# Mixture phase: a slower expert-step schedule over the shared-FFN slots, and a new placement of the closing residual steps

A Trainium2 kernel in raw Bass, reviewed for correctness before it was run.

## The reference

~~~python
import numpy as np
import jax
import jax.numpy as jnp
def _softmax(x, axis=-1):
    return jax.nn.softmax(x, axis=axis)
def _gelu(x):
    return jax.nn.gelu(x, approximate=True)
def _silu(x):
    return jax.nn.silu(x)
def _sigmoid(x):
    return jax.nn.sigmoid(x)
def _layernorm(x, axis=-1, eps=1e-05):
    m = jnp.mean(x, axis=axis, keepdims=True)
    v = jnp.var(x, axis=axis, keepdims=True)
    return (x - m) / jnp.sqrt(v + eps)
def _scatter_add(tgt, idx, src, axis=0):
    return tgt.at[idx].add(src)
def _segment_sum(src, seg, n):
    return jax.ops.segment_sum(src, seg, n)
kernel_name = 'mk_macaron_d2_jaxref_r8_7617b0'
def setup_inputs(seed: int=0):
    np.random.seed(seed)
    _w = jnp.asarray
    def _L0_attn_setup():
        import jax, jax.numpy as jnp
        import numpy as np
        import math
        B, T, DIM, NH = (2, 256, 256, 16)
        HD = DIM // NH
        def rotate_half(x):
            h = x.shape[-1] // 2
            return jnp.concatenate([-x[..., h:], x[..., :h]], axis=-1)
        def rope_tables(t_len, rot_dim, base=10000.0, dtype=jnp.float32):
            inv_freq = 1.0 / base ** (jnp.arange(0, rot_dim, 2, dtype=dtype) / rot_dim)
            t = jnp.arange(t_len, dtype=dtype)
            ang = jnp.einsum('i,j->ij', t, inv_freq)
            return (jnp.sin(ang), jnp.cos(ang))
        def apply_rope(q, k, sin, cos):
            h = q.shape[-1] // 2
            q1, q2 = (q[..., :h], q[..., h:])
            k1, k2 = (k[..., :h], k[..., h:])
            sin = sin[None, None]
            cos = cos[None, None]
            q1r = q1 * cos + rotate_half(q1) * sin
            k1r = k1 * cos + rotate_half(k1) * sin
            return (jnp.concatenate([q1r, q2], axis=-1), jnp.concatenate([k1r, k2], axis=-1))
        key = jax.random.key(seed)
        ks = jax.random.split(key, 5)
        s = 1.0 / math.sqrt(DIM)
        return {'x': jax.random.normal(ks[0], (B, T, DIM), jnp.float32), 'wq': jax.random.normal(ks[1], (DIM, DIM), jnp.float32) * s, 'wk': jax.random.normal(ks[2], (DIM, DIM), jnp.float32) * s, 'wv': jax.random.normal(ks[3], (DIM, DIM), jnp.float32) * s, 'wo': jax.random.normal(ks[4], (DIM, DIM), jnp.float32) * s}
    _L0_attn_in = _L0_attn_setup()
    def _L0_ffn_setup():
        import jax, jax.numpy as jnp
        import numpy as np
        DIM = 256
        HID = 704
        ZERO_POINT = 128.0
        def _qlinear(x, wq, scale):
            W = (wq.astype(jnp.float32) - ZERO_POINT) * scale[:, None]
            return jnp.einsum('bsd,hd->bsh', x, W)
        key = jax.random.key(seed)
        ks = jax.random.split(key, 7)
        B, S = (4, 256)
        sg = jax.random.uniform(ks[1], (HID,)) * (0.02 / np.sqrt(DIM)) + 0.0001
        su = jax.random.uniform(ks[3], (HID,)) * (0.02 / np.sqrt(DIM)) + 0.0001
        sd = jax.random.uniform(ks[5], (DIM,)) * (0.02 / np.sqrt(HID)) + 0.0001
        return {'x': jax.random.normal(ks[0], (B, S, DIM), dtype=jnp.float32), 'wq_gate': jax.random.randint(ks[2], (HID, DIM), 0, 32, dtype=jnp.int32), 's_gate': sg, 'wq_up': jax.random.randint(ks[4], (HID, DIM), 0, 32, dtype=jnp.int32), 's_up': su, 'wq_down': jax.random.randint(ks[6], (DIM, HID), 0, 32, dtype=jnp.int32), 's_down': sd}
    _L0_ffn_in = _L0_ffn_setup()
    def _L1_attn_setup():
        import jax, jax.numpy as jnp
        import numpy as np
        import math
        N_EMBD = 256
        N_HEADS = 16
        HEAD_DIM = N_EMBD // N_HEADS
        CTX = 256
        def alibi_bias(seq_len: int, n_heads: int) -> jnp.ndarray:
            i = jnp.arange(seq_len)[:, None]
            j = jnp.arange(seq_len)[None, :]
            pos = jnp.where(j <= i, (j - i).astype(jnp.float32), 0.0)
            slopes = 2.0 ** (-8.0 / jnp.arange(1, n_heads + 1, dtype=jnp.float32))
            return slopes[:, None, None] * pos[None, :, :]
        def causal_mask(seq_len: int) -> jnp.ndarray:
            i = jnp.arange(seq_len)[:, None]
            j = jnp.arange(seq_len)[None, :]
            return jnp.where(j > i, -jnp.inf, 0.0).astype(jnp.float32)
        key = jax.random.key(seed)
        k_x, k_qkv, k_o = jax.random.split(key, 3)
        scale = 1.0 / math.sqrt(N_EMBD)
        x = jax.random.normal(k_x, (2, CTX, N_EMBD), dtype=jnp.float32)
        W_qkv = jax.random.normal(k_qkv, (N_EMBD, 3 * N_EMBD), dtype=jnp.float32) * scale
        W_o = jax.random.normal(k_o, (N_EMBD, N_EMBD), dtype=jnp.float32) * scale
        return {'x': x, 'W_qkv': W_qkv, 'W_o': W_o}
    _L1_attn_in = _L1_attn_setup()
    def _L1_ffn_setup():
        import jax, jax.numpy as jnp
        import numpy as np
        B, S, H = (2, 256, 256)
        E, K, F = (32, 4, 176)
        FS = 704
        EPS = 1e-06
        CAP = 128
        key = jax.random.key(seed)
        ks = jax.random.split(key, 10)
        s = 0.02
        return {'hidden_states': jax.random.normal(ks[0], (B, S, H), jnp.float32), 'w_norm': 1.0 + 0.02 * jax.random.normal(ks[1], (H,), jnp.float32), 'w_router': s * jax.random.normal(ks[2], (H, E), jnp.float32), 'w_gate': s * jax.random.normal(ks[3], (E, H, F), jnp.float32), 'w_up': s * jax.random.normal(ks[4], (E, H, F), jnp.float32), 'w_down': s * jax.random.normal(ks[5], (E, F, H), jnp.float32), 'sw_gate': s * jax.random.normal(ks[6], (H, FS), jnp.float32), 'sw_up': s * jax.random.normal(ks[7], (H, FS), jnp.float32), 'sw_down': s * jax.random.normal(ks[8], (FS, H), jnp.float32), 'w_shared_gate': s * jax.random.normal(ks[9], (H, 1), jnp.float32)}
    _L1_ffn_in = _L1_ffn_setup()
    _d = {'L0_attn_x': _L0_attn_in['x'], 'L0_attn_wq': _L0_attn_in['wq'], 'L0_attn_wk': _L0_attn_in['wk'], 'L0_attn_wv': _L0_attn_in['wv'], 'L0_attn_wo': _L0_attn_in['wo'], 'L0_ffn_wq_gate': _L0_ffn_in['wq_gate'], 'L0_ffn_s_gate': _L0_ffn_in['s_gate'], 'L0_ffn_wq_up': _L0_ffn_in['wq_up'], 'L0_ffn_s_up': _L0_ffn_in['s_up'], 'L0_ffn_wq_down': _L0_ffn_in['wq_down'], 'L0_ffn_s_down': _L0_ffn_in['s_down'], 'L1_attn_W_qkv': _L1_attn_in['W_qkv'], 'L1_attn_W_o': _L1_attn_in['W_o'], 'L1_ffn_w_norm': _L1_ffn_in['w_norm'], 'L1_ffn_w_router': _L1_ffn_in['w_router'], 'L1_ffn_w_gate': _L1_ffn_in['w_gate'], 'L1_ffn_w_up': _L1_ffn_in['w_up'], 'L1_ffn_w_down': _L1_ffn_in['w_down'], 'L1_ffn_sw_gate': _L1_ffn_in['sw_gate'], 'L1_ffn_sw_up': _L1_ffn_in['sw_up'], 'L1_ffn_sw_down': _L1_ffn_in['sw_down'], 'L1_ffn_w_shared_gate': _L1_ffn_in['w_shared_gate']}
    _x0 = _d['L0_attn_x']
    _d['L0_attn_x'] = jax.random.normal(jax.random.fold_in(jax.random.key(seed), 1), (4, 1024, 256), dtype=_x0.dtype)
    del _x0
    return _d
def reference(L0_attn_x, L0_attn_wq, L0_attn_wk, L0_attn_wv, L0_attn_wo, L0_ffn_wq_gate, L0_ffn_s_gate, L0_ffn_wq_up, L0_ffn_s_up, L0_ffn_wq_down, L0_ffn_s_down, L1_attn_W_qkv, L1_attn_W_o, L1_ffn_w_norm, L1_ffn_w_router, L1_ffn_w_gate, L1_ffn_w_up, L1_ffn_w_down, L1_ffn_sw_gate, L1_ffn_sw_up, L1_ffn_sw_down, L1_ffn_w_shared_gate):
    def _L0_attn_ref(x, wq, wk, wv, wo):
        import jax, jax.numpy as jnp
        import numpy as np
        import math
        B, T, DIM, NH = (2, 256, 256, 16)
        HD = DIM // NH
        def rotate_half(x):
            h = x.shape[-1] // 2
            return jnp.concatenate([-x[..., h:], x[..., :h]], axis=-1)
        def rope_tables(t_len, rot_dim, base=10000.0, dtype=jnp.float32):
            inv_freq = 1.0 / base ** (jnp.arange(0, rot_dim, 2, dtype=dtype) / rot_dim)
            t = jnp.arange(t_len, dtype=dtype)
            ang = jnp.einsum('i,j->ij', t, inv_freq)
            return (jnp.sin(ang), jnp.cos(ang))
        def apply_rope(q, k, sin, cos):
            h = q.shape[-1] // 2
            q1, q2 = (q[..., :h], q[..., h:])
            k1, k2 = (k[..., :h], k[..., h:])
            sin = sin[None, None]
            cos = cos[None, None]
            q1r = q1 * cos + rotate_half(q1) * sin
            k1r = k1 * cos + rotate_half(k1) * sin
            return (jnp.concatenate([q1r, q2], axis=-1), jnp.concatenate([k1r, k2], axis=-1))
        b, t, c = x.shape
        def proj(w):
            return (x @ w.T).reshape(b, t, NH, HD).transpose(0, 2, 1, 3)
        q, k, v = (proj(wq), proj(wk), proj(wv))
        sin, cos = rope_tables(t, HD, dtype=x.dtype)
        q, k = apply_rope(q, k, sin, cos)
        att = jnp.einsum('bhqd,bhkd->bhqk', q, k) * (1.0 / math.sqrt(HD))
        att = jax.nn.softmax(att, axis=-1)
        y = jnp.einsum('bhqk,bhkd->bhqd', att, v)
        y = y.transpose(0, 2, 1, 3).reshape(b, t, c)
        return y @ wo.T
    def _L0_ffn_ref(x, wq_gate, s_gate, wq_up, s_up, wq_down, s_down):
        import jax, jax.numpy as jnp
        import numpy as np
        DIM = 256
        HID = 704
        ZERO_POINT = 128.0
        def _qlinear(x, wq, scale):
            W = (wq.astype(jnp.float32) - ZERO_POINT) * scale[:, None]
            return jnp.einsum('bsd,hd->bsh', x, W)
        gate = _qlinear(x, wq_gate, s_gate)
        gate = jax.nn.silu(gate)
        up = _qlinear(x, wq_up, s_up)
        return _qlinear(gate * up, wq_down, s_down)
    def _L1_attn_ref(x, W_qkv, W_o):
        import jax, jax.numpy as jnp
        import numpy as np
        import math
        N_EMBD = 256
        N_HEADS = 16
        HEAD_DIM = N_EMBD // N_HEADS
        CTX = 256
        def alibi_bias(seq_len: int, n_heads: int) -> jnp.ndarray:
            i = jnp.arange(seq_len)[:, None]
            j = jnp.arange(seq_len)[None, :]
            pos = jnp.where(j <= i, (j - i).astype(jnp.float32), 0.0)
            slopes = 2.0 ** (-8.0 / jnp.arange(1, n_heads + 1, dtype=jnp.float32))
            return slopes[:, None, None] * pos[None, :, :]
        def causal_mask(seq_len: int) -> jnp.ndarray:
            i = jnp.arange(seq_len)[:, None]
            j = jnp.arange(seq_len)[None, :]
            return jnp.where(j > i, -jnp.inf, 0.0).astype(jnp.float32)
        bsz, seq_len, n_embd = x.shape
        qkv = jnp.einsum('bsd,de->bse', x, W_qkv)
        q, k, v = jnp.split(qkv, 3, axis=-1)
        def to_heads(t):
            return t.reshape(bsz, seq_len, N_HEADS, HEAD_DIM).transpose(0, 2, 1, 3)
        q, k, v = (to_heads(q), to_heads(k), to_heads(v))
        attn = jnp.einsum('bhqd,bhkd->bhqk', q, k) / math.sqrt(HEAD_DIM)
        attn = attn + alibi_bias(seq_len, N_HEADS)[None] + causal_mask(seq_len)[None, None]
        attn = jax.nn.softmax(attn, axis=-1)
        y = jnp.einsum('bhqk,bhkd->bhqd', attn, v)
        y = y.transpose(0, 2, 1, 3).reshape(bsz, seq_len, n_embd)
        return jnp.einsum('bsd,de->bse', y, W_o)
    def _L1_ffn_ref(hidden_states, w_norm, w_router, w_gate, w_up, w_down, sw_gate, sw_up, sw_down, w_shared_gate):
        import jax, jax.numpy as jnp
        import numpy as np
        B, S, H = (2, 256, 256)
        E, K, F = (32, 4, 176)
        FS = 704
        EPS = 1e-06
        CAP = 128
        inp = hidden_states
        xf = inp.astype(jnp.float32)
        var = jnp.mean(xf * xf, axis=-1, keepdims=True)
        x = (w_norm * (xf * jax.lax.rsqrt(var + EPS))).astype(inp.dtype)
        Bq, Sq, Hq = x.shape
        x = x.reshape(-1, Hq)
        T = Bq * Sq
        logits = x @ w_router
        probs = jax.nn.softmax(logits.astype(jnp.float32), axis=-1)
        w_topk, sel = jax.lax.top_k(probs, K)
        w_topk = w_topk.astype(x.dtype)
        flat_e = sel.reshape(-1)
        order = jnp.argsort(flat_e)
        sorted_e = flat_e[order]
        counts = jnp.zeros((E,), jnp.int32).at[flat_e].add(1)
        starts = jnp.cumsum(counts) - counts
        pos = jnp.arange(T * K) - starts[sorted_e]
        tok = order // K
        valid = pos < CAP
        dest = jnp.where(valid, pos, CAP)
        buf = jnp.zeros((E, CAP + 1, Hq), x.dtype).at[sorted_e, dest].set(x[tok])
        buf = buf[:, :CAP]
        g = jnp.einsum('ech,ehf->ecf', buf, w_gate)
        u = jnp.einsum('ech,ehf->ecf', buf, w_up)
        y = jnp.einsum('ecf,efh->ech', jax.nn.silu(g) * u, w_down)
        wv = w_topk.reshape(-1)[order] * valid.astype(x.dtype)
        gath = y[sorted_e, jnp.minimum(pos, CAP - 1)]
        out = jnp.zeros((T, Hq), x.dtype).at[tok].add(gath * wv[:, None])
        sh = jax.nn.silu(x @ sw_gate) * (x @ sw_up) @ sw_down
        sh = jax.nn.sigmoid(x @ w_shared_gate) * sh
        out = out + sh
        return inp + out.reshape(Bq, Sq, Hq)
    x = L0_attn_x
    x = x + 0.5 * _L0_ffn_ref(_layernorm(x, axis=-1), L0_ffn_wq_gate, L0_ffn_s_gate, L0_ffn_wq_up, L0_ffn_s_up, L0_ffn_wq_down, L0_ffn_s_down)
    x = x + _L0_attn_ref(_layernorm(x, axis=-1), L0_attn_wq, L0_attn_wk, L0_attn_wv, L0_attn_wo)
    x = x + 0.5 * _L0_ffn_ref(_layernorm(x, axis=-1), L0_ffn_wq_gate, L0_ffn_s_gate, L0_ffn_wq_up, L0_ffn_s_up, L0_ffn_wq_down, L0_ffn_s_down)
    x = x + 0.5 * _L1_ffn_ref(_layernorm(x, axis=-1), L1_ffn_w_norm, L1_ffn_w_router, L1_ffn_w_gate, L1_ffn_w_up, L1_ffn_w_down, L1_ffn_sw_gate, L1_ffn_sw_up, L1_ffn_sw_down, L1_ffn_w_shared_gate)
    x = x + _L1_attn_ref(_layernorm(x, axis=-1), L1_attn_W_qkv, L1_attn_W_o)
    x = x + 0.5 * _L1_ffn_ref(_layernorm(x, axis=-1), L1_ffn_w_norm, L1_ffn_w_router, L1_ffn_w_gate, L1_ffn_w_up, L1_ffn_w_down, L1_ffn_sw_gate, L1_ffn_sw_up, L1_ffn_sw_down, L1_ffn_w_shared_gate)
    return x
_drawn_inputs = setup_inputs
def setup_inputs(seed=0):
    import zlib
    import numpy as np
    out = dict(_drawn_inputs(seed))
    spreads = {}
    factors = {'L0_ffn_s_gate': 8.0,
     'L0_ffn_s_up': 8.0,
     'L0_ffn_s_down': 8.0,
     'L1_ffn_w_norm': 8.0,
     'L1_ffn_w_router': 8.0,
     'L1_ffn_w_gate': 8.0,
     'L1_ffn_w_up': 8.0,
     'L1_ffn_w_down': 8.0,
     'L1_ffn_sw_gate': 7.286,
     'L1_ffn_sw_up': 7.197,
     'L1_ffn_sw_down': 7.182,
     'L1_ffn_w_shared_gate': 8.0}
    for name, (base, spread) in spreads.items():
        noise = np.random.default_rng([zlib.crc32(name.encode()), seed]).standard_normal(out[name].shape)
        drawn = base * np.exp(spread * noise) if base else spread * noise
        out[name] = jnp.asarray(drawn.astype(out[name].dtype))
    for name, factor in factors.items():
        out[name] = (out[name] * factor).astype(out[name].dtype)
    return out
~~~

## The kernel before

This version passed the check below.

Parts that the change does not touch are left out, as marked.

~~~python
import itertools
from contextlib import ExitStack
import concourse.bass as bass
from concourse import mybir
import numpy as np
F32 = mybir.dt.float32
BF16 = mybir.dt.bfloat16
F16 = mybir.dt.float16
I32 = mybir.dt.int32
U32 = mybir.dt.uint32
ALU = mybir.AluOpType
ACT = mybir.ActivationFunctionType
AX = mybir.AxisListType
P = 128
B, T, D = 4, 1024, 256
NTOK = B * T
NT = NTOK // P
TPB = T // P
KC = D // P
NH, HD = 16, 16
FF = 704
FB = -(-FF // P)
NE, TOPK, CAP, EF = 32, 4, 128, 176
EH = EF // 2
DEEP = 4
CT = 4
NCH = NT // CT
CW = CT * P
SUMS = 16
TRASH = P
ZERO_POINT = 128.0
LN_EPS, RMS_EPS = 1e-5, 1e-6
NEG = -1e30
VW = 32
ROPE = HD // 2
LIFT = 1024.0
HLIFT = 2.0 ** -16
START = 1
CONST = {}
# ... lines 40 to 44 left out
NCONST = _at
NKEPT = CONST["spare"][1]
def hid(j):
    return min(P, FF - j * P)
def constants():
    c = np.zeros((P, NCONST), np.float32)
# ... lines 51 to 58 left out
    put("expert", np.tile(np.arange(NE), (P, 1)))
    token = p[:, None] + P * np.arange(NT)[None, :]
    put("iota", np.tile(np.arange(P), (P, 1)))
# ... lines 62 to 66 left out
    for _ in range(3):
        part = (rest.view(np.uint32) & np.uint32(0xFFFF0000)).view(np.float32)
        parts.append(part)
        rest = rest - part
    rows = np.ones((P, NH, T), np.float32)
    rows[0:6] = np.stack(parts + parts, 0)[:, :, None]
    rows[6:9] = np.repeat(P * (np.arange(TPB) - TPB // 2), P)
    rows[9:12] = np.tile(p, TPB)
# ... lines 75 to 83 left out
    put("turns", np.tile(turns, (P // HD, 1, 1)))
    return c
class Core:
    def __init__(self, nc, ctx, dram):
        self.nc, self.dram, self.sems = nc, dram, []
        def sb(name, shape, dt=F32):
            return ctx.enter_context(nc.sbuf_tensor(name, shape, dt))
# ... lines 91 to 96 left out
    def first_weights(self, ctx):
        self.cgT = ctx.enter_context(self.nc.sbuf_tensor("cgT", [P, KC, FF], F16))
        self.cuT = ctx.enter_context(self.nc.sbuf_tensor("cuT", [P, KC, FF], F16))
        self.cdT = ctx.enter_context(self.nc.sbuf_tensor("cdT", [P, FB, D], F16))
        self.hscale = ctx.enter_context(self.nc.sbuf_tensor("hscale", [P, FB, 2], F32))
        self.oscale = ctx.enter_context(self.nc.sbuf_tensor("oscale", [P, D], F32))
        self.wqkvT = ctx.enter_context(self.nc.sbuf_tensor("wqkvT", [P, KC, 3 * D], F32))
        self.woT = ctx.enter_context(self.nc.sbuf_tensor("woT", [P, KC, D], F32))
    def second_weights(self, ctx):
        self.wgT = ctx.enter_context(self.nc.sbuf_tensor("wgT", [P, KC, FF], F32))
        self.wuT = ctx.enter_context(self.nc.sbuf_tensor("wuT", [P, KC, FF], F32))
        self.wdT = ctx.enter_context(self.nc.sbuf_tensor("wdT", [P, FB, D], F32))
# ... lines 109 to 115 left out
def scope(core, ctx):
    nc = core.nc
    def sb(name, shape, dt=F32):
        return ctx.enter_context(nc.sbuf_tensor(name, shape, dt))
    def ps(name, shape, dt=F32):
        return ctx.enter_context(nc.psum_tensor(name, shape, dt))
    def sem(name, start=START):
        semaphore = nc.alloc_semaphore(name=name)
        if start:
            nc.sync.sem_inc(semaphore, start)
        core.sems.append(semaphore)
        return semaphore
    return sb, ps, sem
def prepare_phase(core):
    nc, dram = core.nc, core.dram
    with ExitStack() as ctx:
# ... lines 132 to 152 left out
        for q, (src, dst) in enumerate(((fg, core.cgT), (fu, core.cuT))):
            for kc in range(KC):
                for j in range(FB):
                    jobs.append((src[0:hid(j), j, kc * P:(kc + 1) * P], hid(j), P,
                                 dst[:, kc, j * P:j * P + hid(j)]))
        for j in range(FB):
            for kc in range(KC):
                jobs.append((fd[:, kc, j * P:j * P + hid(j)], P, hid(j), core.cdT[0:hid(j), j, kc * P:(kc + 1) * P]))
        nq = len(jobs)
        for w in range(4):
            dst = core.wqkvT if w < 3 else core.woT
            off = w * D if w < 3 else 0
            for kc in range(KC):
                for m in range(KC):
                    jobs.append((wn[:, w, m, kc * P:(kc + 1) * P], P, P,
                                 dst[:, kc, off + m * P:off + (m + 1) * P]))
        assert len(jobs) % 4 == 0
        nc.all_engine_barrier()
        with nc.Block() as block:
# ... lines 172 to 192 left out
            def _(act):
                for b in range(B):
                    act.dma_start(core.x[:, b * TPB:(b + 1) * TPB, :],
                                  dram["L0_attn_x"][b].rearrange("(i p) d -> p i d", p=P)).then_inc(x_in[b], 16)
                for n in range(1, len(jobs) // 4, 2):
                    act.wait_ge(turned, START + n + 1)
                    for i in range(4):
# ... lines 200 to 203 left out
            def _(dve):
# ... lines 205 to 217 left out
                for k in range(KC):
                    nc.vector.tensor_scalar(fd[:, k, :], qd[:, k, :], ZERO_POINT, None, ALU.subtract).then_inc(deq, 1)
                for n in range(0, len(jobs) // 4, 2):
                    dve.wait_ge(turned, START + n + 1)
                    for i in range(4):
# ... lines 223 to 232 left out
                dve.wait_ge(scaled, START + 3)
                nc.vector.tensor_reduce(ends[:, 0:1], prod[:], AX.X, ALU.max)
                nc.vector.tensor_reduce(ends[:, 1:2], prod[:], AX.X, ALU.min).then_inc(scaled, 1)
                dve.wait_ge(scaled, START + 4)
                nc.vector.scalar_tensor_tensor(out=top[:], in0=ends[:, 1:2], scalar=-1.0, in1=ends[:, 0:1],
                                               op0=ALU.mult, op1=ALU.max).then_inc(scaled, 1)
                dve.wait_ge(scaled, START + 5)
                nc.vector.tensor_scalar(top[:], top[:], 1e-30, None, ALU.max).then_inc(scaled, 1)
                dve.wait_ge(scaled, START + 6)
                nc.vector.reciprocal(inv[:], top[:]).then_inc(scaled, 1)
# ... lines 243 to 250 left out
            def _(pe):
                pe.wait_ge(c_in, START + 16)
                for n in range(len(jobs) // 4):
                    if 4 * n < nq:
                        pe.wait_ge(deq, START + 2 * FB + KC)
# ... lines 256 to 264 left out
def ffn0_phase(core, tag):
    nc = core.nc
    with ExitStack() as ctx:
# ... lines 268 to 295 left out
        with nc.Block() as block:
# ... lines 297 to 304 left out
            def _(pe):
# ... lines 306 to 327 left out
                def down_proj(c, s, i):
                    if i == 0:
                        pe.wait_ge(hl_ready, START + c * FB + FB)
                    pe.wait_ge(out_s, START + c * CT + max(i - 1, 0))
                    for j in range(FB):
                        r = hid(j)
# ... lines 334 to 338 left out
                    for j in range(FB):
                        gate_up(c, s, j)
                        if 1 <= j <= CT and not (isinstance(c, int) and c == 0):
                            down_proj(c - 1, 1 - s, j - 1)
                        if j == 2 and ahead:
                            turn(c + 1)
                turn(0)
                every(pe, chunk)
                for i in range(CT):
                    down_proj(NCH - 1, 1, i)
            @block.gpsimd
            def _(pool):
                def add(c, i):
                    t = c * CT + i
                    pool.wait_ge(out_s, START + t + 1)
                    nc.gpsimd.tensor_tensor(at(core.x, t), out[:, i % 2, :], at(core.x, t), ALU.add).then_inc(x_done, 1)
                def chunk(c, s, ahead):
                    for j in range(FB):
                        if 1 <= j <= CT and not (isinstance(c, int) and c == 0):
                            add(c - 1, j - 1)
                        r = hid(j)
                        pool.wait_ge(hh_ready, START + c * FB + j + 1)
                        nc.gpsimd.tensor_tensor(hl[0:r, s, j, :], hT[0:r, j % 2, :], hh[0:r, s, j, :], ALU.subtract).then_inc(hl_ready, 1)
                every(pool, chunk)
                for i in range(CT):
                    add(NCH - 1, i)
            @block.scalar
            def _(act):
                nc.scalar.activation(core.rstd[:], core.mv[:, :, 1], ACT.Sqrt, bias=core.eps[:, 0:1]).then_inc(root, 1)
                def keep_xT(c, s):
                    for b in range(2):
                        act.wait_ge(turned, START + c * CT + 2 * b + 2)
                        nc.scalar.activation(xh[:, s, :, b * 2 * P:(b + 1) * 2 * P], tp[:, b], ACT.Copy).then_inc(xh_ready, 1)
                def upper_part(c, s, j):
                    r = hid(j)
                    act.wait_ge(h_ready, START + c * FB + j + 1)
                    nc.scalar.activation(hh[0:r, s, j, :], hT[0:r, j % 2, :], ACT.Copy).then_inc(hh_ready, 1)
                def tanh(c, j):
                    r = hid(j)
                    act.wait_ge(gu_ready, START + c * FB + j + 1)
                    if j or not (isinstance(c, int) and c == 0):
                        act.wait_ge(h_ready, START + c * FB + j - 1)
                    nc.scalar.activation(silu[0:r, j % 2, :], gate[0:r, j % 2, :], ACT.Tanh,
                                         scale=core.hscale[0:r, j, 0:1]).then_inc(silu_ready, 1)
                def chunk(c, s, ahead):
                    for j in range(FB):
                        tanh(c, j)
                        if j:
                            upper_part(c, s, j - 1)
                        if j == 3 and ahead:
                            keep_xT(c + 1, 1 - s)
                    upper_part(c, s, FB - 1)
                keep_xT(0, 0)
                every(act, chunk)
            @block.vector
            def _(dve):
                dve.wait_ge(root, START + 1)
                nc.vector.reciprocal(core.rstd[:], core.rstd[:]).then_inc(scales, 1)
                dve.wait_ge(scales, START + 1)
                nc.vector.tensor_scalar(core.rstd[:], core.rstd[:], LIFT, None, ALU.mult).then_inc(scales, 1)
                dve.wait_ge(scales, START + 2)
                def means(c):
                    dve.wait_ge(normed, START + c * CT)
                    own = core.x[:, bass.ds(c * CT, CT), :].rearrange("p i (a d) -> p i a d", a=SUMS)
                    nc.vector.tensor_reduce(sums[:], own, AX.X, ALU.add).then_inc(meaned, 1)
                    dve.wait_ge(meaned, START + c * 3 + 1)
                    nc.vector.tensor_reduce(mean[:], sums[:], AX.X, ALU.add).then_inc(meaned, 1)
                    dve.wait_ge(meaned, START + c * 3 + 2)
                    nc.vector.tensor_scalar(mean[:], mean[:], 1.0 / D, None, ALU.mult).then_inc(meaned, 1)
                def normalise(c, i):
                    t = c * CT + i
                    if i == 0:
                        if not (isinstance(c, int) and c == 0):
                            dve.wait_ge(turned, START + c * CT)
                        dve.wait_ge(meaned, START + (c + 1) * 3)
                    nc.vector.tensor_scalar(xn[:, i, :], at(core.x, t), mean[:, i:i + 1],
                                            col(core.rstd, t), ALU.subtract, ALU.mult).then_inc(normed, 1)
                def hidden(c, j):
                    r = hid(j)
                    dve.wait_ge(silu_ready, START + c * FB + j + 1)
                    nc.vector.scalar_tensor_tensor(out=silu2[0:r, j % 2, :], in0=silu[0:r, j % 2, :], scalar=1.0,
                                                   in1=gate[0:r, j % 2, :], op0=ALU.add, op1=ALU.mult).then_inc(silu2_s, 1)
                    dve.wait_ge(silu2_s, START + c * FB + j + 1)
                    if j or not (isinstance(c, int) and c == 0):
                        dve.wait_ge(hl_ready, START + c * FB + j - 1)
                    nc.vector.scalar_tensor_tensor(out=hT[0:r, j % 2, :], in0=silu2[0:r, j % 2, :], scalar=core.hscale[0:r, j, 1:2],
                                                   in1=up[0:r, j % 2, :], op0=ALU.mult, op1=ALU.mult).then_inc(h_ready, 1)
                def lower_parts(c, s):
                    for b in range(2):
                        dve.wait_ge(xh_ready, START + c * 2 + b + 1)
                        cols = slice(b * 2 * P, (b + 1) * 2 * P)
                        nc.vector.tensor_tensor(xl[:, s, :, cols], tp[:, b], xh[:, s, :, cols], ALU.subtract).then_inc(xT_ready, 1)
                def residual(c, i):
                    t = c * CT + i
                    dve.wait_ge(down_ready, START + t + 1)
                    dve.wait_ge(x_done, START + c * CT + max(i - 1, 0))
                    nc.vector.tensor_tensor(out[:, i % 2, :], down[:, i % 2, 0:D], core.oscale[:], ALU.mult).then_inc(out_s, 1)
                def statistics(c, i):
                    dve.wait_ge(scales, START + 1)
                    dve.wait_ge(x_done, START + c * CT + i + 1)
                    nc.vector.bn_stats(bn[:, i, :], at(core.x, c * CT + i)).then_inc(stats, 1)
                def aggregate(c):
                    dve.wait_ge(stats, START + c * (CT + 1) + CT)
                    nc.vector.memset(carrier[:], 0.0)
                    for i in range(CT):
                        last = nc.vector.bn_aggr(mv4[:, i, :], bn[:, i, :])
                    last.then_inc(stats, 1)
                    dve.wait_ge(stats, START + (c + 1) * (CT + 1))
                    nc.vector.tensor_copy(core.mv[:, bass.ds(c * CT, CT), :], mv4[:])
                def chunk(c, s, ahead):
                    for j in range(FB):
                        hidden(c, j)
                        before = not (isinstance(c, int) and c == 0)
                        if 1 <= j <= CT and before:
                            residual(c - 1, j - 1)
                            if j > 1:
                                statistics(c - 1, j - 2)
                        if j == 4 and ahead:
                            lower_parts(c + 1, 1 - s)
                        if j == 2 and ahead > 1:
                            means(c + 2)
                        if j in (3, 5) and ahead > 1:
                            normalise(c + 2, j - 3)
                            normalise(c + 2, j - 2)
                    if before:
                        statistics(c - 1, CT - 1)
                        aggregate(c - 1)
                means(0)
                for i in range(CT):
                    normalise(0, i)
                means(1)
                lower_parts(0, 0)
                for i in range(CT):
                    normalise(1, i)
                every(dve, chunk)
                for i in range(CT):
                    residual(NCH - 1, i)
                for i in range(CT):
                    statistics(NCH - 1, i)
                aggregate(NCH - 1)
def mixture_phase(core, tag, load, final):
    nc, dram = core.nc, core.dram
    NR = NE + 1
    RT = 8
    NS = NT // RT
    VALS = 5
    ROWS = 4
    STEPS = 17
    LAG = 3
    acc = dram["acc"]
    slots = [(c, j) for c in range(NCH) for j in range(FB)] + [(NCH, j) for j in range(CT + 1)]
    FIRST = NS * FB + 5
    per_slot = {}
    step, n = 0, FIRST
    while step < NE + LAG:
        k = min(2 + n % 2, NE + LAG - step)
        per_slot[slots[n]] = range(step, step + k)
        step, n = step + k, n + 1
    LAST = n - 1
    finishes = {}
    for q in range(NCH):
        finishes.setdefault(max(n + 3 + q // 2, (q + 1) * FB + CT), []).append(q)
    finishes = {slots[n]: qs for n, qs in finishes.items()}
    def acc_bank(n):
        return 0 if FIRST <= n <= LAST else n % 2
    def prior(n):
        return max((m for m in range(n) if acc_bank(m) == acc_bank(n)), default=-1)
    def down_bank(c, i):
        return 4 + i % 2 if c == NCH - 1 else 4
    with ExitStack() as ctx:
        sb, ps, sem = scope(core, ctx)
        xn = sb(tag + "xn", [P, 2, RT, D])
        xT = sb(tag + "xT", [P, KC, NTOK])
        silu = sb(tag + "silu", [P, 2, CW])
        silu2 = sb(tag + "silu2", [P, 2, CW])
        hT = sb(tag + "hT", [P, 2, FB, CW])
        wn = sb(tag + "wn", [P, KC])
        wr = sb(tag + "wr", [P, KC, NR])
        both = sb(tag + "both", [P, NT])
        keep = sb(tag + "keep", [P, NT])
        shift = sb(tag + "shift", [P, NT])
        tmp = sb(tag + "tmp", [P, NT])
        zero = sb(tag + "zero", [P, D])
        tri = sb(tag + "tri", [P, P], BF16)
        ones = sb(tag + "ones", [P, P], BF16)
        lg = sb(tag + "lg", [P, RT, NR])
        lmax = sb(tag + "lmax", [P, RT])
        prob = sb(tag + "prob", [P, RT, NE])
        total = sb(tag + "total", [P, RT])
        hgate = sb(tag + "hgate", [P, NT])
        top = sb(tag + "top", [P, RT, 8])
        topi = sb(tag + "topi", [P, RT, 8], U32)
        topf = sb(tag + "topf", [P, RT, TOPK])
        hot = sb(tag + "hot", [P, RT, TOPK, NE], BF16)
        hotr = sb(tag + "hotr", [P, RT, TOPK, NE])
        count = sb(tag + "count", [P, RT, NE])
        mask = sb(tag + "mask", [P, RT, NE], BF16)
        before_ = sb(tag + "before", [P, RT + 1, NE], BF16)
        pos = sb(tag + "pos", [P, RT, TOPK])
        wrest = sb(tag + "wrest", [P, RT, TOPK])
        vals = sb(tag + "vals", [P, NT, TOPK, VALS], BF16)
        spots = sb(tag + "spots", [P, RT, TOPK, CAP], BF16)
        marks = sb(tag + "marks", [P, RT, TOPK, VALS, NE], BF16)
        free = sb(tag + "free", [P, NE])
        place = sb(tag + "place", [P, NE])
        index = sb(tag + "index", [P, NE], I32)
        weight = sb(tag + "weight", [P, NE])
        wgu = sb(tag + "wgu", [P, DEEP, KC, 2 * EF])
        wd = sb(tag + "wd", [EH, DEEP, 2, D])
        xg = sb(tag + "xg", [P, DEEP, D])
        xgT = sb(tag + "xgT", [P, 2, KC, P])
        e_silu = sb(tag + "e_silu", [P, 2, EF])
        e_silu2 = sb(tag + "e_silu2", [P, 2, EF])
        e_h = sb(tag + "e_h", [P, 2, EF])
        e_hT = sb(tag + "e_hT", [EH, 2, 2, P])
        ys = sb(tag + "ys", [P, 2, D])
        bn = sb(tag + "bn", [P, NT, 6])
        back_in = xn[:].rearrange("p s (h i) d -> p (s h) i d", h=RT // CT)
        bank = ps(tag + "bank", [P, 8, 512])
        logits = bank[:, 5, 0:RT * NR].rearrange("p (i e) -> p i e", i=RT)
        ranks = bank[:, 5, 0:RT * NE].rearrange("p (i e) -> p i e", i=RT)
        table = bank[:, 7, 0:VALS * NE].rearrange("p (v e) -> p v e", v=VALS)
        e_dn, e_ht, e_gu, e_tp = bank[:, 5, 0:D], bank[0:EH, 1, 0:D], bank[:, 6, 0:2 * EF], bank[:, 7, 0:D]
        names = ("w_in s_in zeroed root1 root2 scales setup cleared normed turned xT_kept logit_s lg_kept shifted exp_s gated route "
                 "masked ranked ranks_used pos_s marked spotted tabled index_s gu silu_s silu2_s h_s down_s scaled x_done "
                 "e_turned xgT_s e_gu_s e_silu_s e_silu2_s e_h_s h_turned hT_s dn_s y_s posted finished stats aggregated sent")
        (w_in, s_in, zeroed, root1, root2, scales, setup, cleared, normed, turned, xT_kept, logit_s, lg_kept, shifted, exp_s, gated, route,
         masked, ranked, ranks_used, pos_s, marked, spotted, tabled, index_s, gu_ready, silu_ready, silu2_s, h_ready, down_ready, scaled,
         x_done, e_turned, xgT_s, e_gu_s, e_silu_s, e_silu2_s, e_h_s, h_turned, hT_s, dn_s, y_s, posted, finished, stats, aggregated,
         sent) = (sem(tag + n) for n in names.split())
        xn_sent = [sem(f"{tag}xn_sent{s}") for s in range(2)]
        back = [sem(f"{tag}back{s}") for s in range(ROWS)]
        w_slot = [sem(f"{tag}w_slot{s}") for s in range(DEEP)]
        gathered = [sem(f"{tag}gathered{s}", 0) for s in range(DEEP)]
        added = sem(tag + "added", 0)
        ident = core.const("ident")
        nc.all_engine_barrier()
        with nc.Block() as block:
            @block.sync
            def _(sp):
                sp.dma_start(wn[:].rearrange("p (k a) -> p k a", a=1),
                             dram["L1_ffn_w_norm"].rearrange("(k p a) -> p k a", p=P, a=1)).then_inc(s_in, 16)
                sp.dma_start(wr[:, :, 0:NE], dram["L1_ffn_w_router"].rearrange("(k p) e -> p k e", p=P)).then_inc(s_in, 16)
                sp.dma_start(wr[:, :, NE:NR], dram["L1_ffn_w_shared_gate"].rearrange("(k p) e -> p k e", p=P)).then_inc(s_in, 16)
                full = (FB - 1) * P
                if load:
                    sp.dma_start(core.wgT[:], dram["L1_ffn_sw_gate"].rearrange("(k p) f -> p k f", p=P)).then_inc(w_in, 16)
                    sp.dma_start(core.wuT[:], dram["L1_ffn_sw_up"].rearrange("(k p) f -> p k f", p=P)).then_inc(w_in, 16)
                    sp.dma_start(core.wdT[:, 0:FB - 1, :], dram["L1_ffn_sw_down"][0:full].rearrange("(j p) d -> p j d", p=P)).then_inc(w_in, 16)
                    sp.dma_start(core.wdT[0:hid(FB - 1), FB - 1, :], dram["L1_ffn_sw_down"][full:FF]).then_inc(w_in, 16)
                def send_xn(r):
                    sp.wait_ge(normed, START + (r + 1) * RT)
                    rows = dram["xn"][r * RT * P:(r + 1) * RT * P, :]
                    sp.dma_start(rows.rearrange("(i p) d -> p i d", p=P), xn[:, r % 2]).then_inc(xn_sent[r % 2], 16)
                def weights(e):
                    s = e % DEEP
                    if e >= DEEP:
                        sp.wait_ge(dn_s, START + e - DEEP + 1)
                    for w, name in enumerate(("L1_ffn_w_gate", "L1_ffn_w_up")):
                        sp.dma_start(wgu[:, s, :, w * EF:(w + 1) * EF],
                                     dram[name][e].rearrange("(k p) f -> p k f", p=P)).then_inc(w_slot[s], 16)
                    sp.dma_start(wd[:, s], dram["L1_ffn_w_down"][e].rearrange("(h f) d -> f h d", h=2)).then_inc(w_slot[s], 16)
                def rows_of(tensor, q):
                    return tensor[q * CW:(q + 1) * CW, :].rearrange("(i p) d -> p i d", p=P)
                def fetch(q):
                    if q >= ROWS:
                        sp.wait_ge(finished, START + q - ROWS + 1)
                    sp.dma_start(back_in[:, q % ROWS], rows_of(acc, q)).then_inc(back[q % ROWS], 16)
                send_xn(0)
                sp.wait_ge(cleared, START + 1)
                sp.dma_start(dram["xn"][NTOK:NTOK + TRASH, :], zero[:]).then_inc(zeroed, 16)
                for q in range(NT + 1):
                    sp.dma_start(acc[q * P:(q + 1) * P, :], zero[:]).then_inc(zeroed, 16)
                for e in range(DEEP):
                    weights(e)
                for r in range(1, NS):
                    send_xn(r)
                for e in range(DEEP, NE):
                    weights(e)
                sp.wait_ge(added, 16 * NE)
                for q in range(ROWS):
                    fetch(q)
                for q in range(NCH):
                    if final:
                        sp.wait_ge(finished, START + q + 1)
                        sp.dma_start(rows_of(dram["out"], q), core.x[:, q * CT:(q + 1) * CT, :]).then_inc(sent, 16)
                    if q + ROWS < NCH:
                        fetch(q + ROWS)
                if final:
                    sp.wait_ge(sent, START + 16 * NCH)
            @block.gpsimd
            def _(pool):
                for r in range(NS):
                    pool.wait_ge(setup, START + 2 + 4 * (r + 1))
                    if r:
                        pool.wait_ge(tabled, START + r * RT)
                    for i in range(RT):
                        nc.gpsimd.tensor_tensor(marks[:, i], spread(hot[:, i], 2, VALS), spread(vals[:, r * RT + i], 3, NE),
                                                ALU.mult).then_inc(marked, 1)
                def gather(e):
                    s = e % DEEP
                    if e >= DEEP:
                        pool.wait_ge(e_turned, START + e - DEEP + 1)
                    pool.sem_inc(posted, 1)
                    nc.gpsimd.indirect_dma_start(out=xg[:, s, :], out_offset=None, in_=dram["xn"],
                                                 in_offset=bass.IndirectOffsetOnAxis(ap=index[:, e:e + 1], axis=0),
                                                 bounds_check=NTOK + TRASH - 1, oob_is_err=True).then_inc(gathered[s], 16)
                def add(e):
                    pool.wait_ge(y_s, START + e + 1)
                    if e:
                        pool.wait_ge(added, 16 * e)
                    pool.sem_inc(posted, 1)
                    nc.gpsimd.indirect_dma_start(out=acc, out_offset=bass.IndirectOffsetOnAxis(ap=index[:, e:e + 1], axis=0),
                                                 in_=ys[:, e % 2, :], in_offset=None, compute_op=ALU.add,
                                                 bounds_check=NTOK + TRASH - 1, oob_is_err=True).then_inc(added, 16)
                pool.wait_ge(zeroed, START + 16 * (NT + 2))
                for s in range(2):
# ... lines 656 to 665 left out
            def _(pe):
# ... lines 667 to 698 left out
                def gate_up(c, j):
# ... lines 700 to 704 left out
                    if j == 0:
                        pe.wait_ge(xT_kept, START + max((c + 1) * CT // 2, RT // 2))
                    for w, out in ((core.wgT, bank[:, acc_bank(n), :]), (core.wuT, bank[:, 2 + acc_bank(n), :])):
                        for k in range(KC):
# ... lines 709 to 769 left out
                if load:
                    pe.wait_ge(w_in, START + 64)
                for c, j in slots:
                    if c < NCH:
                        gate_up(c, j)
# ... lines 775 to 788 left out
            def _(act):
# ... lines 790 to 832 left out
                for p in range(RT // 2):
                    keep_xT(0, p)
                for c, j in slots:
                    if c < NCH:
                        tanh(c, j)
# ... lines 838 to 844 left out
            def _(dve):
# ... lines 846 to 893 left out
                def shift_logits(r):
# ... lines 895 to 898 left out
                    dve.wait_ge(lg_kept, START + r + 1)
                    link(r, nc.vector.tensor_reduce(lmax[:], lg[:, :, 0:NE], AX.X, ALU.max))
                    nc.vector.tensor_tensor(prob[:], lg[:, :, 0:NE], spread(lmax[:], 2, NE), ALU.subtract).then_inc(shifted, 1)
                def choose(r):
# ... lines 903 to 908 left out
                    for i in range(RT):
                        last = nc.vector.max(top[:, i, :], prob[:, i, :])
                    link(r, last)
                    dve.wait_ge(gated, START + r + 1)
# ... lines 913 to 965 left out
                def expert_step(n):
                    e = n - 1
                    if 0 <= e < NE:
# ... lines 969 to 974 left out
                        nc.vector.tensor_tensor(e_h[:, e % 2, :], e_silu2[:, e % 2, :], e_gu[:, EF:2 * EF], ALU.mult).then_inc(e_h_s, 1)
                    e = n - LAG
                    if 0 <= e < NE:
                        dve.wait_ge(dn_s, START + e + 1)
# ... lines 979 to 998 left out
                nc.vector.tensor_copy(vals[:, :, :, 1], spread(core.const("token_lo"), 2, TOPK)).then_inc(setup, 1)
                for c, j in slots:
                    if c < NCH:
                        hidden(c, j)
# ... lines 1003 to 1025 left out
                    for n in per_slot.get((c, j), ()):
                        expert_step(n)
                    for q in finishes.get((c, j), ()):
                        finish(q)
                if not final:
# ... lines 1031 to 1038 left out
def attention_phase(core, tag, second):
    nc, dram = core.nc, core.dram
    W = 6 * HD + (6 if second else 0)
    WM = W + 3
    GH = 4
    NG = NH // GH
    BG = B * NG
    HALF = 512
    QH = T // HALF
    KPH = HALF // P
    VS = HD + 1
    SB = 3
    NJ = 8
    units = [(h, kt, max(0, kt - KPH * h) * P if second else 0)
             for h in range(QH) for kt in range(KPH * (h + 1) if second else TPB)]
    U = len(units)
    chunks = [(j, qt, kh, min(HALF, (qt + 1) * P - kh * HALF) if second else HALF)
              for j in range(GH) for qt in range(TPB) for kh in range(2)
              if not second or (qt + 1) * P > kh * HALF]
    C = len(chunks)
    AHEAD = 4 * C // U
# ... lines 1060 to 1062 left out
    def some(lo, hi):
        return [("chunk", s) for s in range(lo, min(hi, BG * C))]
    opening = ([("tokens", 0, n) for n in range(4)] + [("proj", 0, n) for n in range(4)]
               + some(0, 4) + [("value", 0, 0)] + some(4, 8) + [("value", 0, 1)] + some(8, 12) + [("value", 0, 2)]
# ... lines 1067 to 1075 left out
    for G in range(BG):
        b, g = G // NG, G % NG
        if g == 0:
# ... lines 1079 to 1082 left out
            if b + 1 < B:
                for k in range(4):
                    beside[G, 2 * k].append(("tokens", b + 1, k))
                    beside[unit_of("value", b + 1, k)].append(("value", b + 1, k))
                for n in range(NJ):
                    beside[unit_of("proj", b + 1, n)].append(("proj", b + 1, n))
        if G:
            beside[G, y_late].insert(0, ("turn_y", G - 1, 1))
# ... lines 1091 to 1100 left out
    with ExitStack() as ctx:
# ... lines 1102 to 1105 left out
        Z = sb(tag + "Z", [P, 2, HALF])
        R = sb(tag + "R", [P, HALF])
        parts = sb(tag + "parts", [P, 4, 3, HALF], BF16)
        QT = sb(tag + "QT", [WM, NH, T], BF16)
        KT = sb(tag + "KT", [WM, NH, T], BF16)
        V = sb(tag + "V", [P, TPB, NH, HD])
        Vg = sb(tag + "Vg", [P, NG, TPB, GH * VS + VW - VS])
        E = sb(tag + "E", [P, 2, GH, HALF])
# ... lines 1114 to 1143 left out
        with nc.Block() as block:
            @block.sync
            def _(sp):
# ... lines 1147 to 1191 left out
                for b in range(1, B):
                    for n in range(NJ):
                        G, u = unit_of("proj", b, n)
                        todo.append((G * U + u + 4, write, (b, n)))
                    for g in range(NG):
                        G, u = unit_of("proj", b, 3 if g < 2 else 7)
                        todo.append((max(G * U + u + 5, ((b - 1) * NG + g + 1) * U), load, (b, g)))
                for _, step, which in sorted(todo, key=lambda x: x[0]):
                    step(*which)
            @block.gpsimd
            def _(pool):
# ... lines 1203 to 1434 left out
            def _(dve):
# ... lines 1436 to 1470 left out
                def maxima(G):
                    dve.wait_ge(freed_dve, freed_at(("chunk", (G + 1) * C - 1)))
                    if G:
                        dve.wait_ge(filled, START + place["turn_m", G - 1] + 1)
                    nc.vector.tensor_reduce(m[:], mx[:], AX.X, ALU.max).then_inc(m_step, 1)
                    dve.wait_ge(m_step, START + G * 5 + 1)
                    nc.vector.tensor_scalar(mparts[:, :, 0, :], m[:], -1.0, None, ALU.mult).then_inc(m_step, 1)
# ... lines 1478 to 1484 left out
                def take(x):
# ... lines 1486 to 1489 left out
                    if kind == "chunk":
                        j, qt, kh, w = chunks[x[1] % C]
                        nc.vector.tensor_reduce(mx[:, j, qt, kh:kh + 1], out[:, 0:w], AX.X, ALU.max).then_inc(freed_dve, 1)
                    elif kind == "turn_m":
                        dve.wait_ge(m_rows, START + x[1] * GH * 16)
# ... lines 1495 to 1569 left out
OUT_SHAPE = (NTOK + TRASH, D)
def program(nc, dram):
    nc.disable_value_cache = True
    with ExitStack() as ctx:
        ctx.enter_context(nc.allow_non_contiguous_dma(reason="per-channel scales, once"))
        core = Core(nc, ctx, dram)
        dram["xn"] = nc.dram_tensor("normalised", (NTOK + TRASH, D), F32, kind="Internal").ap()
        dram["acc"] = nc.dram_tensor("acc", (NTOK + TRASH, D), F32, kind="Internal").ap()
        dram["parts"] = nc.dram_tensor("parts", (B, 2, 3, D, T), BF16, kind="Internal").ap()
# ... lines 1579 to 1590 left out
_INS = ['L0_attn_x', 'L0_attn_wq', 'L0_attn_wk', 'L0_attn_wv', 'L0_attn_wo', 'L0_ffn_wq_gate', 'L0_ffn_s_gate',
# ... lines 1592 to 1594 left out
def kernel(**inputs):
# ... lines 1596 to 1602 left out
    for name, a in arrays.items():
        dram[name[3:]] = nc.dram_tensor(name, a.shape, mybir.dt.from_np(a.dtype), kind="ExternalInput").ap()
    dram["out"] = nc.dram_tensor("out_0", OUT_SHAPE, F32, kind="ExternalOutput").ap()
# ... lines 1606 to 1609 left out
~~~

## The change

The change spreads the 35 expert pipeline steps more thinly over the shared feed-forward slots. It issues five steps per three slots instead of five per two, so each slot carries a more even load on the tensor, scalar and vector engines. The steps that add the scattered expert sums back into the residual follow the new end of the expert pipeline, and a clamp keeps them inside the slot list.

~~~diff
--- before.py
+++ after.py
@@ -490,15 +490,15 @@
     FIRST = NS * FB + 5
     per_slot = {}
     step, n = 0, FIRST
     while step < NE + LAG:
-        k = min(2 + n % 2, NE + LAG - step)
+        k = min(2 - (n % 3 == 0), NE + LAG - step)
         per_slot[slots[n]] = range(step, step + k)
         step, n = step + k, n + 1
     LAST = n - 1
     finishes = {}
     for q in range(NCH):
-        finishes.setdefault(max(n + 3 + q // 2, (q + 1) * FB + CT), []).append(q)
+        finishes.setdefault(min(max(n + 2 + q // 3, (q + 1) * FB + CT), len(slots) - 1), []).append(q)
     finishes = {slots[n]: qs for n, qs in finishes.items()}
     def acc_bank(n):
         return 0 if FIRST <= n <= LAST else n % 2
     def prior(n):
~~~

## The check

The check is the build for the chip, then a run in the instruction-level simulator with its race detector on. The run must end, and the outputs must be finite and agree with the reference within bounds. The ways it can end:

A. it passes
B. a data race: two accesses to the same memory (SBUF, PSUM or DRAM) that nothing orders, a PSUM bank conflict among them
C. a semaphore race: a wait that different increments can meet, or an increment or clear that is not ordered with a wait and can change what the wait sees
D. deadlock or hang: instructions wait on each other for ever, whether the build finds the cycle, the simulator stops, or the run times out
E. NaN or inf turns up in an output or on the way
F. wrong values: finite, but they differ from the reference by more than the check allows
G. a read of memory that was never written or still holds another tile's data, or an access out of bounds
H. the build refuses the kernel: no space, an operand or instruction that the hardware rules do not allow, or a check of the builder such as low-precision accumulation
I. the chip stops the program with an error

## The review, before the run

**Schedule in numbers.** NT=32, NS=4, FB=6, NCH=8 and CT=4. There are 53 slots (0..52), and `FIRST` = 29.
- Before: three and two steps alternate, so 35 steps fill slots 29..42 and `LAST` = 42.
- After: `2 - (n % 3 == 0)` gives 2,1,2 repeated, so slots 29..49 are filled and `LAST` = 49. Slot 47 holds steps 30 and 31, slot 48 holds 32, and slot 49 holds 33 and 34.

Every step 0..34 is issued once, and no index leaves `slots`. Expert steps now also run in slots 48 and 49, where c == NCH. The DVE loop runs them outside `if c < NCH`; the PE and ACT loops presumably do the same.

**Closing steps.** `n` is 50, so `max(52 + q//3, 6q+10)` clamped to 52 puts all eight finishes in slot 52, in order 0..7. The residual of chunk 7, i=3 belongs to that slot and precedes the finishes. `fetch(q)` for q >= 4 waits for `finished` >= START+q-3, which the earlier finishes supply. `sp.wait_ge(added, 16 * NE)` needs y of expert 31, produced in slot 49. No cycle appears.

**Banks 0 to 3.** `acc_bank` is 0 for slots 29..49, and `gate_up` stops at slot 47. From slot 30 every later gate/up pair therefore uses banks 0 and 2, with `prior(n)` = n-1. DVE runs `hidden(n-1)` before its expert steps of that slot, the pattern slots 30..42 already had. `e_ht` keeps bank 1, and no gate output returns there after the experts. Safe.

**Banks 6 and 7.** `e_gu` and `e_tp` start at the same `FIRST`, and nothing else uses them later. Safe.

**Bank 5.** This place deserves the least trust. `e_dn` is `bank[:, 5, 0:D]`, but `down_bank` returns `4 + i % 2 if c == NCH - 1`, so the last chunk's i=1 and i=3 outputs also go to bank 5. That test depends on the chunk number, not on `LAST`. These projections run in slots 50 and 52.

With the old schedule, DVE read the last `e_dn` in slot 42. The last chunk's projection must wait for `hidden` of slot 47, which follows that read in DVE program order. That wait alone made bank 5 free, so no explicit wait on `y_s` was needed.

With the new schedule, DVE reads `e_dn` for experts 30 and 31 in steps 33 and 34, both in slot 49 (`e = n - LAG`). PE can write `e_dn` for expert 31 in slot 49 and then start down projection i=1 into the same columns.
- The `hidden` count of 48 is reached in DVE slot 47, before those reads.
- A double-buffered wait in the style of ffn0 (`max(i - 1, 0)`) asks only for a residual from the previous chunk.
- Even a wait for residual (7,0) would not help, because DVE appears to do the residual before that slot's expert steps.

Unless the omitted `down_proj` waits for `y_s` at START+32, PE overwrites bank 5 while DVE still has to read it. The Trainium skill's page "PSUM — Partial Sum Buffer" says that two engines touching one bank and quadrant together collide, and that hardware does not arbitrate. Here the same bytes are overwritten too. The damaged `ys` for expert 31 would then be scatter-added.

**Other buffers.** `ys`, `xg`, `wgu` and the gather/add semaphores count per expert and do not depend on slots. Their order is unchanged, and at most two steps now share a slot where three did. Numerics, shapes, dtypes and SBUF size are untouched. The first expert writes to bank 5 come no earlier than before, so the ranks and logits there are still clear.

**Remaining doubt.** The body of the mixture `down_proj` is not shown, and one explicit `y_s` wait there would make the change safe.

Chances: A 0.35, B 0.54, C 0.02, D 0.04, E 0.01, F 0.02, G 0.01, H 0.01, I 0.00.

Forecast: B

## The result

The version failed with a data race.

~~~text
PsumBankConflict: PSUM bank conflict (core 0): DVE READ(d4_bank) and the earlier PE WRITE(d4_bank) both use PSUM bank 5, partitions 0-31, and nothing orders them: the earlier instruction is PE instruction #6195 and engine DVE is only synchronized with PE instructions through #6194. Two engines may not access one 2048-byte PSUM bank within the same 32-partition quadrant at the same time, reads included and whether or not their bytes overlap (here partitions 0-127 on PE and 0-127 on DVE): the bank is one single-ported RAM per partition and the hardware does not arbitrate. On trn2 the NEFF runs to completion and NRT reports TRAINIUM_NC_ERROR_TYPE_PSUM_COLLISION (NRT_EXEC_COMPLETED_WITH_ERR, code 1004), a colliding read can return corrupted data and a colliding Activation or DVE write is mostly dropped; measured for every pairing of a PE write, an Activation read or write and a DVE read or write in one block, clean across quadrants and across banks. Order the two with a semaphore wait, or put them on different banks. (neuron-cc's scheduler fences such pairs, in a pass concourse does not run; Tile serializes the accesses to each PSUM bank.)
Prior Instruction I-20410 :  PE Matmult wait:S[d4_x_done]>=29 out=[dt.float32@d4_bank_set+2560:[[4096, 128], [1, 256]]] in=[dt.float32@wdT_set:[[1536, 128], [1, 256]], dt.float32@d4_hT_set+3200:[[6144, 128], [1, 128]]] start_tensor_calc=True stop_tensor_calc=False tile_size=(128, 128) tile_position=(0, 0) 
Current Instruction I-21927 : DVE TensorScalarPtr wait:S[d4_added]>=480 out=[dt.float32@d4_ys_set+256:[[512, 128], [1, 256]]] in=[dt.float32@d4_bank_set+2560:[[4096, 128], [1, 256]], dt.float32@d4_weight_set+31:[[32, 128], [1, 1]], 0.25] op0=AluOpType.mult reverse0=False op1=AluOpType.mult reverse1=False apply_transpose=False is_tensor_scalar_addr=False is_scalar_tensor_tensor=False is_tensor_tensor_scan=False negate_second_output=False  update:S[d4_y_s]++1
~~~

## The repair

A later version passed the same check. Against the failing version:

~~~diff
--- before.py
+++ after.py
@@ -498,19 +498,19 @@
     finishes = {}
     for q in range(NCH):
         finishes.setdefault(min(max(n + 2 + q // 3, (q + 1) * FB + CT), len(slots) - 1), []).append(q)
     finishes = {slots[n]: qs for n, qs in finishes.items()}
     def acc_bank(n):
         return 0 if FIRST <= n <= LAST else n % 2
     def prior(n):
         return max((m for m in range(n) if acc_bank(m) == acc_bank(n)), default=-1)
     def down_bank(c, i):
-        return 4 + i % 2 if c == NCH - 1 else 4
+        return 4
     with ExitStack() as ctx:
         sb, ps, sem = scope(core, ctx)
         xn = sb(tag + "xn", [P, 2, RT, D])
         xT = sb(tag + "xT", [P, KC, NTOK])
         silu = sb(tag + "silu", [P, 2, CW])
         silu2 = sb(tag + "silu2", [P, 2, CW])
         hT = sb(tag + "hT", [P, 2, FB, CW])
         wn = sb(tag + "wn", [P, KC])
         wr = sb(tag + "wr", [P, KC, NR])
~~~

## Why

**The two instructions.** The DVE instruction writes `d4_ys_set+256`, which is half 1 of `ys`. It takes the scalar `d4_weight_set+31` and waits for `d4_added>=480`, which is 16·30. That is the step that scales expert 31's output. It reads `d4_bank_set+2560`; 2560 = 5·512, so this is bank 5, columns 0 to 255: `e_dn`.

The PE instruction writes the same 256 columns of bank 5. Its stationary operand is `d4_hT_set+3200`. A partition of `hT` holds 2·6·512 = 6144 values, and 3200 = 3072 + 128, so this is half 1, j = 0, token tile i = 1. Its wait is `d4_x_done>=29`, and 29 = START + 7·CT + 0. It is therefore the first matmul of the last chunk's down projection for i = 1. `4 + i % 2 if c == NCH - 1` sends that output to bank 5.

**Why nothing orders them.** `e_dn` and the last chunk's odd down projections shared bank 5 before the change too. They used to be kept apart by time.
- The old line `k = min(2 + n % 2, ...)` put the 35 steps in slots 29 to 42. DVE made its last `e_dn` read in slot 42. The last chunk's projection needs the hidden results of chunk 7, up to slot 47, which DVE produces later in its own order. That dependence covered the read without any wait aimed at it.
- The new line `k = min(2 - (n % 3 == 0), ...)` gives 2,1,2 and fills slots 29 to 49. Step 34, which by `e = n - LAG` handles expert 31, is in slot 49, after the last hidden result.

The PE wait of 29 asks for 28 counts of `x_done`, which as numbered are the tiles of chunks 0 to 6. It says nothing about the read of expert 31. In the simulator the DVE read, which also waits on the scatter-add count `added`, came after PE #6195 wrote bank 5. The tool reports DVE as synchronised only through PE #6194. That fits a `dn_s` signal from the matmul just before, but #6194 itself is not printed.

**The repair.** The only changed line makes `down_bank` return 4 for every chunk. No down projection then touches bank 5, so `e_dn` no longer has that second writer. No expert view uses bank 4: `e_dn`, `e_ht`, `e_gu` and `e_tp` are in banks 5, 1, 6 and 7. This cures the fault, because the shared storage is gone. The price is that the last chunk loses its second output bank.

The new step rate is kept by the repair. It exposed the sharing but is sound without it. The `finishes` line and its clamp are also kept and have nothing to do with the conflict.

**Not settled.** The body of this phase's `down_proj` is left out. With only bank 4, tile i = 1 must wait for the DVE read of tile i = 0, and a wait of 29 would be one count short of that. Since the repaired version passed with the race detector on, the wait presumably follows `down_bank`, or another omitted line orders the pair. The tile i = 3 also went to bank 5; the run stopped before saying anything of it. Keeping the two banks and adding a PE wait on `y_s` for START + 32 before the first bank-5 projection would be another cure (not run).

## On a chip

It can do harm on a chip, depending on when the two engines reach the bank. The tool message and the Trainium skill's page "PSUM — Partial Sum Buffer" both say that the hardware does not arbitrate, that a run in which the two accesses collide ends with status 1004, and that a colliding read can return wrong data. Here the columns are also the same, so by the code a late DVE read would take the down projection's values as expert 31's output and pass them to the scatter-add.

## The review in hindsight

The review was right, in the letter and in the pair of accesses. The deciding step was to set the lifetime of `e_dn` against the second user of its bank: "That test depends on the chunk number, not on `LAST`." It then placed the last read in slot 49 by `e = n - LAG`, past the `hidden` of slot 47 that had given the old order.

It also predicted the kind of wait: "A double-buffered wait in the style of ffn0 (`max(i - 1, 0)`) asks only for a residual from the previous chunk." The message shows just that value, `d4_x_done>=29` for i = 1. Its remaining doubt, an explicit `y_s` wait in the omitted body, was stated as a doubt and did not turn the forecast. No real flaw shows in the step that decided it.

## What to carry to other kernels

When a schedule is stretched or moved, list every buffer or PSUM bank whose two users were apart only because one phase ended before the other began, and work out the last read and the first write again in slot numbers. A semaphore wait orders only what is itself ordered before the increments it waits for; check that the late read lies before the increment being waited for. Compare PSUM users by bank and quadrant, and look for helpers that choose a bank by loop index while the other user's lifetime follows the schedule.
